# A change to a kernel

A Trainium2 kernel in raw Bass. Each change is traced through the code before it is run; then its result is given, and at the end why.

## The inputs

The reference program's inputs, by name, type and shape:

~~~text
x: float32 [3125, 256]
src: int32 [53125]
dst: int32 [53125]
edge_weight: float32 [53125]
L0_gnn_W0: float32 [128, 256]
L0_gnn_b0: float32 [128]
L0_gnn_W1: float32 [128, 128]
L0_gnn_b1: float32 [128]
L0_mix_wq: float32 [256, 256]
L0_mix_wk: float32 [256, 256]
L0_mix_wv: float32 [256, 256]
L0_mix_wo: float32 [256, 256]
L0_mix_bo: float32 [256]
L0_mix_ln_k_g: float32 [64]
L0_mix_ln_k_b: float32 [64]
L0_mix_ln_v_g: float32 [64]
L0_mix_ln_v_b: float32 [64]
L0_ffn_gate_w: float32 [256, 8]
L0_ffn_gate_b: float32 [8]
L0_ffn_w1: float32 [8, 256, 1024]
L0_ffn_b1: float32 [8, 1024]
L0_ffn_w2: float32 [8, 1024, 256]
L0_ffn_b2: float32 [8, 256]
~~~

## The kernel

This version passes the check below. Parts that the changes do not touch are left out, as marked.

~~~python
from contextlib import ExitStack, contextmanager
import concourse.bass as bass
from concourse import mybir
from concourse.alu_op_type import AluOpType as ALU
F32 = mybir.dt.float32
BF16 = mybir.dt.bfloat16
F16 = mybir.dt.float16
I32 = mybir.dt.int32
ACT = mybir.ActivationFunctionType
AX_X = mybir.AxisListType.X
ds = bass.ds
N = 3125
E = 53125
D = 256
H = 128
P = 128
NT = 25
NE = 8
CAPX = 489
XS = 512
F = 1024
NH = 8
HD = 64
FMAX = 3.4028234663852886e38
LAST = N - (NT - 1) * P
NP = NT * P
NR = 25
NG = NT * NR
CAP = P
EP = 125
# ... lines 31 to 42 stand in the diff
def ge(eng, semaphore, value):
    if not isinstance(value, int) or value > 0:
        eng.wait_ge(semaphore, value)
def tiles(eng, step):
    for j in range(SLOTS):
        step(j, j)
    with eng.Fori(1, NT // SLOTS) as i:
        for s in range(SLOTS):
            step(i * SLOTS + s, s)
def tiles_ahead(eng, ahead, step):
    ahead(0, 0)
    for j in range(SLOTS):
        ahead(j + 1, (j + 1) % SLOTS)
        step(j, j)
    with eng.Fori(1, NT // SLOTS - 1) as i:
        for s in range(SLOTS):
            ahead(i * SLOTS + s + 1, (s + 1) % SLOTS)
            step(i * SLOTS + s, s)
    for s in range(SLOTS):
        j = NT - SLOTS + s
        if j + 1 < NT:
            ahead(j + 1, (s + 1) % SLOTS)
        step(j, s)
def straight_ahead(ahead, step):
    ahead(0, 0)
    for j in range(NT):
        if j + 1 < NT:
            ahead(j + 1, (j + 1) % SLOTS)
        step(j, j % SLOTS)
def graph_program(nc, a, out):
    ctx = ExitStack()
    with ctx:
        def sb(name, shape, dt=F32):
            return ctx.enter_context(nc.sbuf_tensor(name, shape, dt))
        def sem(name):
            return ctx.enter_context(nc.semaphore(name))
        def dram(name, shape, dt=F32):
            return nc.dram_tensor(name, shape, dt, kind="Internal").ap()
        rec_dram = dram("rec_dram", [CAP * NG, 4])
        adj_dram = dram("adj_dram", [NT, P, NP])
        xbuf_dram = dram("xbuf_dram", [NE * XS, D])
        ybuf_dram = dram("ybuf_dram", [NE * XS, D])
        X1 = sb("X1", [P, NT, D])
        XN = sb("XN", [P, NT, D])
        HT = sb("HT", [P, 2, NP])
        ADJ = sb("ADJ", [P, SLOTS, NP])
        P01 = sb("P01", [P, NT, D])
        Y = sb("Y", [P, NT, H])
        stage = sb("stage", [P, SLOTS, D])
        p01 = P01[:, :, :].rearrange("p t d -> p (t d)")
        src_i = p01[0:EP, 0:ET].bitcast(I32)
        dst_i = p01[0:EP, ET:2 * ET].bitcast(I32)
        val = p01[0:EP, 2 * ET:3 * ET]
        srcf = p01[0:EP, 3 * ET:4 * ET]
        dstf = p01[0:EP, 4 * ET:5 * ET]
        quo = p01[0:EP, 5 * ET:6 * ET]
        key = p01[0:EP, 6 * ET:6 * ET + ET + 2]
        pos_all = p01[0:EP, 7 * ET + 2:8 * ET + 2]
        rec = p01[0:EP, 8 * ET + 2:12 * ET + 2].rearrange("p (t f) -> p t f", f=4)
# ... lines 102 to 109 stand in the diff
        iota_n = sb("iota_n", [P, P])
        ones_f = sb("ones_f", [P, P])
        ident = sb("ident", [P, P])
        before_f = sb("before_f", [P, P])
        before = sb("before", [P, P], BF16)
        upto = sb("upto", [P, P])
        notbefore = sb("notbefore", [P, P], BF16)
        ones_b = sb("ones_b", [P, P], BF16)
        pos5 = sb("pos5", [EP, 2, B5])
        idx5 = sb("idx5", [EP, 2, B5], I32)
        rec5 = sb("rec5", [EP, 2, B5, 4])
        dummy = sb("carrier", [P, 4])
        work = sb("work", [P, SLOTS, D])
        ohc = work[:, :, 0:P]
        ohr = work[:, :, P:2 * P]
        idx_all = dst_i
        big_all = srcf
        low_all = dstf
        pmax = sb("pmax", [EP, 1])
# ... lines 129 to 134 stand in the diff
        W0_n = htf[:, 1536:1792]
        W1_n = htf[:, 1792:1920]
        b1_n = htf[0:NE, 1920:2944]
        wkvT = htf[:, 2944:3968].rearrange("p (c n) -> p c n", c=2)
        wq_n = p01[:, 5104:5616].rearrange("p (r n) -> p r n", r=2)
        woT = p01[:, 5616:6128].rearrange("p (r n) -> p r n", r=2)
        W0T = sb("W0T", [P, 2, H])
        W1T = sb("W1T", [P, H])
        b1T = sb("b1T", [P, F // P, NE])
        gate_w = sb("gate_w", [P, 2, NE])
        rows = sb("rows", [1, 2 * D + NE + 2 * D])
        bo_r = rows[:, 0:D]
        gb1_r = rows[:, D:D + H]
        gate_b = rows[:, D + H:D + H + NE]
        vg_r = rows[:, 2 * D + NE:2 * D + NE + HD]
        vb_r = rows[:, 2 * D + NE + HD:2 * D + NE + 2 * HD]
        cols = sb("cols", [P, 4])
        gvb = sb("gvb", [P, 2, HD])
        hm = sb("hm", [P, 2, NH])
        KC = adjf[:, 0:NT * 512].rearrange("p (t n) -> p t n", t=NT)
        sq = adjf[:, NT * 512:NT * 512 + SLOTS * 512].rearrange("p (s n) -> p s n", s=SLOTS)
        hvar = sb("hvar", [P, NT * NH])
        hrs = sb("hrs", [P, NT * NH])
        hta = adjf[:, NT * 512 + SLOTS * 512:NT * 512 + SLOTS * 512 + NT * NH]
        khat = sq
# ... lines 160 to 167 left out
        LG = yf[:, 0:NT * NE].rearrange("p (t e) -> p t e", e=NE)
        OH8 = yf[:, NT * NE:2 * NT * NE].rearrange("p (t e) -> p t e", e=NE)
        ta8 = kvp[:, :, :].rearrange("p a b -> p (a b)")[:, 0:NT * NE].rearrange("p (t e) -> p t e", e=NE)
        tb8 = M[:, 0, 0:NT * NE].rearrange("p (t e) -> p t e", e=NE)
        tc8 = M[:, 1, 0:NT * NE].rearrange("p (t e) -> p t e", e=NE)
        rt = yf[:, 2 * NT * NE:3 * NT * NE].rearrange("p (a t) -> p a t", t=NT)
# ... lines 174 to 186 left out
        zpad = sb("zpad", [P, 1])
# ... lines 188 to 190 left out
        nanm = work[:, 0:2, :].bitcast(I32)
        bst = sb("bst", [P, NT, 6])
        lnm = sb("lnm", [P, NT])
        lnr = sb("lnr", [P, NT])
        lna = sb("lna", [P, NT])
        lnb = sb("lnb", [P, NT])
        ps = ctx.enter_context(nc.psum_tensor("ps", [P, 8, 512], F32))
        s_edge = sem("s_edge")
        s_x = sem("s_x")
        s_zero = sem("s_zero")
        s_recz = sem("s_recz")
        s_const = sem("s_const")
        s_constv = sem("s_constv")
        s_dve = sem("s_dve")
# ... lines 205 to 208 left out
        s_rec = sem("s_rec")
        s_prep = sem("s_prep")
        s_scat = [sem(f"s_scat{i}") for i in range(2)]
# ... lines 212 to 220 left out
        s_xn = sem("s_xn")
        s_stats = sem("s_stats")
        s_var = sem("s_var")
        s_root = sem("s_root")
        s_carry = sem("s_carry")
        s_tile = sem("s_tile")
# ... lines 227 to 236 stand in the diff
        s_sq = sem("s_sq")
        s_hred = sem("s_hred")
        s_hvar = sem("s_hvar")
        s_hroot = sem("s_hroot")
        s_khat = sem("s_khat")
        s_kvt = sem("s_kvt")
        s_kvp = sem("s_kvp")
# ... lines 244 to 273 left out
        s_max = sem("s_max")
# ... lines 275 to 303 left out
        def _(sp):
            sp.dma_start(src_i, a["src"].rearrange("(p t) -> p t", t=ET)).then_inc(s_edge, 16)
            sp.dma_start(dst_i, a["dst"].rearrange("(p t) -> p t", t=ET)).then_inc(s_edge, 16)
# ... lines 307 to 309 left out
            for dst, src in ((wk_n, half("L0_mix_wk")), (wv_n, half("L0_mix_wv")), (wo_n, half("L0_mix_wo")), (wq_n[:, :, :], half("L0_mix_wq")),
# ... lines 311 to 318 left out
                sp.dma_start(dst, src).then_inc(s_w, 16)
            sp.wait_ge(s_zero, 3)
            sp.dma_start(rec_dram.rearrange("(s g) f -> s (g f)", g=NG), zeros).then_inc(s_recz, 16)
            sp.dma_start(X1[:, 0:NT - 1, :], a["x"][0:(NT - 1) * P, :].rearrange("(j p) d -> p j d", p=P)).then_inc(s_x, 16)
            sp.wait_ge(s_const, 6)
            sp.dma_start(X1[0:LAST, NT - 1, :], a["x"][(NT - 1) * P:N, :]).then_inc(s_x, 16)
            for i in range(4):
                sp.dma_start(xbuf_dram.rearrange("(p c) d -> p (c d)", p=P)[:, i * 2048:(i + 1) * 2048], zeros[:, 0:2048]).then_inc(s_xz, 16)
            sp.wait_ge(s_scat[0], 16 * B5 * ((NB + 1) // 2))
            sp.wait_ge(s_scat[1], 16 * B5 * (NB // 2))
            sp.dma_start(recL.rearrange("p g f -> p (g f)"), rec_dram.rearrange("(s g) f -> s (g f)", g=NG)).then_inc(s_recl, 16)
# ... lines 330 to 339 left out
            with more_rounds(sp) as k:
                sp.wait_ge(m_zero, k)
                sp.dma_start(rec_dram.rearrange("(s g) f -> s (g f)", g=NG), zeros).then_inc(m_clear, 16)
                sp.wait_ge(m_scat, 16 * ET)
                sp.dma_start(recL.rearrange("p g f -> p (g f)"), rec_dram.rearrange("(s g) f -> s (g f)", g=NG)).then_inc(m_recl, 16)
# ... lines 345 to 362 left out
            for l in (0, 1):
# ... lines 364 to 375 left out
                tiles(sp, load)
# ... lines 377 to 391 left out
            with sp.Fori(0, NE // 2 - 1) as i:
# ... lines 393 to 396 left out
            for s in range(2):
                ystore(NE - 2 + s, s)
            for j in range(NT):
                sp.wait_ge(s_fin, j + 1)
                n = P if j < NT - 1 else LAST
                sp.dma_start(out[j * P:j * P + n, :], XN[0:n, j, :]).then_inc(s_out, 16)
            sp.wait_ge(s_odd, 1)
            with sp.If(sp.value_load(odd[0:1, 0:1], min_val=0, max_val=1) > 0):
                for j in range(NT):
                    n = P if j < NT - 1 else LAST
                    sp.wait_ge(s_fixed, j + 1)
                    sp.dma_start(out[j * P:j * P + n, :], XN[0:n, j, :]).then_inc(s_again, 16)
                sp.wait_ge(s_again, 16 * NT)
            sp.wait_ge(s_out, 16 * NT)
# ... lines 411 to 417 stand in the diff
            gp.wait_ge(s_const, 2)
            gp.affine_select(out=before_f[:, :], in_=ones_f[:, :], compare_op=ALU.is_gt, fill=0.0,
                             base=0, pattern=[[1, P]], channel_multiplier=-1).then_inc(s_const, 1)
            gp.affine_select(out=ident[:, :], in_=ones_f[:, :], compare_op=ALU.is_equal, fill=0.0,
                             base=0, pattern=[[1, P]], channel_multiplier=-1).then_inc(s_const, 1)
            gp.affine_select(out=upto[:, :], in_=ones_f[:, :], compare_op=ALU.is_ge, fill=0.0,
                             base=0, pattern=[[1, P]], channel_multiplier=-1).then_inc(s_const, 1)
            gp.memset(X1[:, NT - 1, :], 0.0).then_inc(s_const, 1)
            gp.wait_ge(s_recz, 16)
            gp.wait_ge(s_zero, 3)
            def scatter(b, q):
                gp.wait_ge(s_idx, b + 1)
                gp.wait_ge(s_rec, b + 1)
# ... lines 431 to 433 left out
                for i in range(B5):
                    gp.indirect_dma_start(rec_dram[:, :], bass.IndirectOffsetOnAxis(ap=idx5[:, q, i:i + 1], axis=0),
                                          rec5[:, q, i, :], None, bounds_check=CAP * NG - 1, oob_is_err=False).then_inc(s_scat[q], 16)
            scatter(0, 0)
            with gp.Fori(0, NB // 2) as m:
# ... lines 439 to 443 left out
            with more_rounds(gp) as k:
# ... lines 445 to 449 left out
                with gp.Fori(0, NB) as b:
                    batch = k * NB + b - NB
                    gp.tensor_copy(idx5[:, 0, :], idx_all[:, ds(b * B5, B5)]).then_inc(m_copy, 1)
                    gp.tensor_copy(rec5[:, 0, :, :], rec[:, ds(b * B5, B5), :]).then_inc(m_copy, 1)
                    gp.wait_ge(m_copy, batch * 2 + 2)
                    gp.tensor_tensor(dummy[:, 0:1], dummy[:, 1:2], dummy[:, 2:3], ALU.add).then_inc(m_own, 1)
                    for i in range(B5):
                        gp.indirect_dma_start(rec_dram[:, :], bass.IndirectOffsetOnAxis(ap=idx5[:, 0, i:i + 1], axis=0),
                                              rec5[:, 0, i, :], None, bounds_check=CAP * NG - 1, oob_is_err=False).then_inc(m_scat, 16)
                    gp.wait_ge(m_scat, b * (16 * B5) + 16 * B5)
# ... lines 460 to 465 left out
            for j in range(NT):
                n = P if j < NT - 1 else LAST
                gp.indirect_dma_start(xbuf_dram[:, :], bass.IndirectOffsetOnAxis(ap=sidx[0:n, j:j + 1], axis=0),
                                      XN[0:n, j, :], None, bounds_check=NE * XS - 1, oob_is_err=False).then_inc(s_disp, 16)
            for s in range(2):
                gp.wait_ge(s_yst[s], 16 * NE // 2)
# ... lines 472 to 476 left out
        def _(act):
            act.wait_ge(s_prep, 1)
            def batch(b, q, first):
                if not first:
                    act.wait_ge(s_scat[q], 16 * B5 * ((b - q) // 2) if isinstance(b, int) else first_wait(b, q))
                nc.scalar.copy(rec5[:, q, :, :], rec[:, ds(b * B5, B5), :]).then_inc(s_rec, 1)
# ... lines 483 to 503 stand in the diff
                g0, g1 = PARTS[c][0:2]
                act.wait_ge(s_hot, (j * len(PARTS) + c) * 2 + 1)
                act.sem_inc(m_carry, 1)
                for g in range(g0 + DW, g1):
                    nc.scalar.activation(bc[k][:, g, :], bc[k][:, g, :], ACT.Copy, scale=recL[:, ds(j * NR + g, 1), 2]).then_inc(s_wgt, 1)
            def evac(j, slot, c, first):
                if c == 0 and not first:
                    act.wait_ge(s_ast[slot], (j - slot) * 8)
                for q in range(*PARTS[c][2:4]):
                    w = min(4, NR - 4 * q)
                    act.wait_ge(s_bmm, j * NR + 4 * q + w)
                    dst = ADJ[:, slot, :].rearrange("p (r g) -> p r g", g=NR)[:, :, 4 * q:4 * q + w]
                    nc.scalar.copy(dst, ps[:, q, 0:w * P].rearrange("p (g r) -> p r g", r=P)).then_inc(s_bev, 1)
            def both(j, slot, first):
                for c in range(len(PARTS)):
                    if not (isinstance(j, int) and j == NT - 1):
                        weigh(j + 1, 1 - slot, c)
                    evac(j, slot, c, first)
# ... lines 522 to 525 left out
            with act.Fori(1, NT // 2) as i:
# ... lines 527 to 529 left out
            act.wait_ge(s_xn, NT)
            for half in range(2):
                def st(j, slot, first):
                    if not (first and half == 0):
                        act.wait_ge(s_tile, half * NT + j - SLOTS + 1)
                    nc.scalar.copy(stage[:, slot, :], XN[:, ds(j, 1), :].rearrange("p a d -> p (a d)")).then_inc(s_stage, 1)
                for j in range(SLOTS):
                    st(j, j, True)
                with act.Fori(1, NT // SLOTS) as i:
# ... lines 539 to 541 left out
                for dd in range(2):
                    for q in range(4):
                        c = (half * 4 + q) * CHUNK
                        nc.scalar.copy(HT[:, dd, c:c + CHUNK], ps[:, dd * 4 + q, 0:CHUNK]).then_inc(s_acc, 1)
# ... lines 546 to 551 left out
            def tanh0(j, s):
                act.wait_ge(s_sum[0], j + 1)
                nc.scalar.activation(work[:, s, 0:H], work[:, s, 0:H], ACT.Tanh).then_inc(s_tanh[0], 1)
            for l in (0, 1):
                def st(j, s):
                    if l == 0:
                        if isinstance(j, int):
                            act.wait_ge(phase["hn", "turned"], NT)
                            act.wait_ge(phase["hn", "read"], NT)
                        else:
                            act.wait_ge(s_zt[0], j - SLOTS + 1)
                        nc.scalar.copy(stage[:, s, 0:H], Y[:, ds(j, 1), :].rearrange("p a d -> p (a d)")).then_inc(s_stage, 1)
                    else:
                        if isinstance(j, int):
                            act.wait_ge(phase["sm0", "turned"], NT)
# ... lines 567 to 569 left out
                        nc.scalar.copy(stage[:, s, 0:H], P01[:, ds(j, 1), 0:H].rearrange("p a d -> p (a d)")).then_inc(s_stage, 1)
# ... lines 571 to 578 left out
                for q in range(8):
# ... lines 580 to 582 left out
                    else:
                        nc.scalar.copy(HT[:, 0, c:c + CHUNK], ps[:, q, 0:CHUNK]).then_inc(s_z[l], 1)
# ... lines 585 to 594 left out
            nc.scalar.activation(lnr[:, :], lnb[:, :], ACT.Sqrt).then_inc(s_root, 1)
            act.wait_ge(s_exp8, 1)
            nc.scalar.activation(ta8, tb8, ACT.Exp).then_inc(s_exp8, 1)
            def rows_out(e, s):
                for c in range(2):
                    act.wait_ge(s_xbt, 2 * e + c + 1)
                    nc.scalar.copy(xbT[:, s, c, :], ps[:, c, :]).then_inc(s_xbv, 1)
            def hidden(e):
                for f in range(8):
# ... lines 604 to 606 left out
                    nc.scalar.activation(hmT[:, f, 0:CAPX], ps[:, 2 + f % 3, 0:CAPX], ACT.Relu, bias=b1T[:, f, ds(e, 1)]).then_inc(s_hidv, 1)
# ... lines 608 to 617 left out
        def _(dve):
            v = nc.vector
            chain = [0]
            def link(ins):
                chain[0] += 1
                ins.then_inc(s_dve, 1)
                dve.wait_ge(s_dve, chain[0])
            def norm_scale(n):
                me, se, mo, so = bst[:, :, 1], bst[:, :, 2], bst[:, :, 4], bst[:, :, 5]
                link(v.tensor_tensor(lnm[:, :], me, mo, ALU.add))
                link(v.tensor_scalar(lnm[:, :], lnm[:, :], 0.5, None, ALU.mult))
                link(v.tensor_tensor(lna[:, :], me, mo, ALU.subtract))
                link(v.scalar_tensor_tensor(out=lna[:, :], in0=lna[:, :], scalar=0.25, in1=lna[:, :], op0=ALU.mult, op1=ALU.mult))
                link(v.tensor_tensor(lnb[:, :], se, so, ALU.add))
                link(v.scalar_tensor_tensor(out=lnb[:, :], in0=lnb[:, :], scalar=1.0 / D, in1=lna[:, :], op0=ALU.mult, op1=ALU.add))
                v.tensor_scalar(lnb[:, :], lnb[:, :], EPS, None, ALU.add).then_inc(s_var, 1)
                dve.wait_ge(s_root, n + 1)
                link(v.reciprocal(lna[:, :], lnr[:, :]))
                link(v.tensor_tensor(lna[:, :], lna[:, :], lnb[:, :], ALU.mult))
                link(v.tensor_tensor(lnr[:, :], lnr[:, :], lna[:, :], ALU.add))
                link(v.tensor_scalar(lnr[:, :], lnr[:, :], 0.5, None, ALU.mult))
                link(v.reciprocal(lnr[:, :], lnr[:, :]))
# ... lines 640 to 645 left out
            link(v.tensor_scalar(quo, quo, MAGIC, MAGIC, ALU.add, ALU.subtract))
            link(v.scalar_tensor_tensor(out=rec[:, :, 0], in0=quo, scalar=-float(P), in1=dstf, op0=ALU.mult, op1=ALU.add))
            link(v.tensor_scalar(key[:, 0:ET], quo, float(NR), None, ALU.mult))
            link(v.tensor_scalar(quo, srcf, 1.0 / NR, 0.5 / NR - 0.5, ALU.mult, ALU.add))
            link(v.tensor_scalar(rec[:, :, 1], quo, MAGIC, MAGIC, ALU.add, ALU.subtract))
            link(v.scalar_tensor_tensor(out=quo, in0=rec[:, :, 1], scalar=-float(NR), in1=srcf, op0=ALU.mult, op1=ALU.add))
            link(v.tensor_tensor(key[:, 0:ET], key[:, 0:ET], quo, ALU.add))
            link(v.memset(key[:, ET:ET + 2], -1.0))
            link(v.tensor_copy(rec[:, :, 2], val))
            v.memset(rec[:, :, 3], 0.0).then_inc(s_prep, 1)
            dve.wait_ge(s_const, 6)
            link(v.tensor_copy(iota_g[:, :], iota_i))
            link(v.tensor_copy(iota_n[:, :], iota_i[:, 0:P]))
            link(v.tensor_copy(before[:, :], before_f[:, :]))
            link(v.tensor_scalar(notbefore[:, :], before_f[:, :], -1.0, 1.0, ALU.mult, ALU.add))
            v.tensor_copy(ones_b[:, :], ones_f[:, :]).then_inc(s_constv, 1)
            dve.wait_ge(s_zero, 3)
            def onehot(t, slot):
# ... lines 664 to 670 stand in the diff
            def slots(b, q, wait):
                if wait is not None:
                    dve.wait_ge(s_scat[q], wait)
                dve.wait_ge(s_rankrd, (b + 1) * B5)
                v.scalar_tensor_tensor(out=idx5[:, q, :], in0=pos5[:, q, :], scalar=float(NG),
                                       in1=key[:, ds(b * B5, B5)], op0=ALU.mult, op1=ALU.add).then_inc(s_idx, 1)
                v.tensor_copy(pos_all[:, ds(b * B5, B5)], pos5[:, q, :])
            onehot(0, 0)
            onehot(1, 1)
            for i in range(B5):
                rank(i, i, i % 2, 0)
            slots(0, 0, None)
            for i in range(B5):
                rank(B5 + i, i, (i + 1) % 2, 1)
            slots(1, 1, None)
# ... lines 686 to 698 stand in the diff
            dve.wait_ge(s_max, 2)
            link(v.tensor_reduce(prow[:, 0:1], ps[0:1, 7, 0:EP], AX_X, ALU.max))
# ... lines 701 to 743 stand in the diff
            dve.wait_ge(s_hroot, 1)
            link(v.reciprocal(hta, hrs[:, :]))
            link(v.tensor_tensor(hta, hta, hvar[:, :], ALU.mult))
            link(v.tensor_tensor(hrs[:, :], hrs[:, :], hta, ALU.add))
            link(v.tensor_scalar(hrs[:, :], hrs[:, :], 0.5, None, ALU.mult))
            link(v.reciprocal(hrs[:, :], hrs[:, :]))
            def normed(j, s):
                ge(dve, s_kvt, j - SLOTS + 1)
                v.tensor_tensor(khat[:, s, :].rearrange("p (h d) -> p h d", d=HD),
# ... lines 753 to 758 stand in the diff
                g_v = gvb[:, 0, :].unsqueeze(1).to_broadcast([P, 2, HD])
                b_v = gvb[:, 1, :].unsqueeze(1).to_broadcast([P, 2, HD])
                t = work[:, 0, 0:P].rearrange("p (h d) -> p h d", d=HD)
                u = work[:, 1, 0:P].rearrange("p (h d) -> p h d", d=HD)
                k2 = kvp[:, c, :].rearrange("p (h d) -> p h d", d=HD)
                link(v.tensor_tensor(k2, ps[:, 4 + c, 0:P].rearrange("p (h d) -> p h d", d=HD), g_v, ALU.mult))
# ... lines 765 to 774 left out
                link(v.memset(kvp[0:HD, c, HD:P], 0.0))
                link(v.memset(kvp[HD:P, c, 0:HD], 0.0))
            v.engine_nop().then_inc(s_kvp, 1)
            dve.wait_ge(s_t1, 1)
            v.tensor_copy(work[:, 0, :], ps[:, 0, 0:D])
            v.tensor_copy(work[:, 1, :], ps[:, 1, 0:D]).then_inc(s_t1v, 1)
# ... lines 781 to 783 left out
            def mixed(j, s):
                dve.wait_ge(phase["mixb", "prod"], j + 1)
                xj = X1[:, ds(j, 1), :].rearrange("p a d -> p (a d)")
                v.tensor_tensor(xj, xj, ps[:, 5 + s % 3, 0:D], ALU.add).then_inc(phase["mixb", "read"], 1)
            tiles_ahead(dve, turn("mixb"), mixed)
            dve.wait_ge(s_recl, 16)
            def pairs(j, k, first):
                for g0, g1, _, _ in PARTS:
                    if not first:
# ... lines 793 to 807 left out
            dve.wait_ge(s_bmm, NG)
            v.memset(HT[:, :, 8 * CHUNK:NP], 0.0).then_inc(s_tail, 1)
            dve.wait_ge(s_rounds, 1)
            with more_rounds(dve) as k:
# ... lines 812 to 814 left out
                v.scalar_tensor_tensor(out=low_all, in0=pos_all, scalar=float(NG), in1=key[:, 0:ET], op0=ALU.mult, op1=ALU.add).then_inc(m_dve, 1)
# ... lines 816 to 832 left out
            def hrow(j, s):
                dve.wait_ge(phase["hn", "turned"], j + 1)
                v.tensor_copy(XN[:, j, :], ps[:, s, 0:D])
                v.tensor_copy(Y[:, j, :], ps[:, s, D:D + H]).then_inc(phase["hn", "read"], 1)
            for j in range(NT):
                hrow(j, j % 7)
            for l in (0, 1):
                def mx(j, s):
                    dve.wait_ge(phase[f"sm{l}", "turned"], j + 1)
                    ge(dve, s_ex[l], j - SLOTS + 1)
                    v.tensor_reduce(nmx[:, s:s + 1], ps[:, s % 3, 0:H], AX_X, ALU.max, negate=True).then_inc(s_nm[l], 1)
                def scaled(j, s):
# ... lines 845 to 848 left out
                    if l == 0:
                        v.tensor_scalar(o, work[:, s, 0:H], rrec[:, s:s + 1], None, ALU.mult).then_inc(s_sm[0], 1)
# ... lines 851 to 855 left out
                if l == 0:
                    def summed(j, s):
# ... lines 858 to 861 left out
                        v.tensor_tensor(work[:, s, 0:H], P01[:, ds(j, 1), 0:H].rearrange("p a d -> p (a d)"),
                                        XN[:, ds(j, 1), 0:H].rearrange("p a d -> p (a d)"), ALU.add).then_inc(s_sum[0], 1)
                    def added0(j, s):
                        dve.wait_ge(s_tanh[0], j + 1)
                        xj = X1[:, ds(j, 1), 0:H].rearrange("p a d -> p (a d)")
                        v.tensor_tensor(xj, xj, work[:, s, 0:H], ALU.add).then_inc(s_x1h, 1)
# ... lines 868 to 872 left out
            def stats(j, s):
                dve.wait_ge(s_x1, j + 1)
                v.bn_stats(bst[:, ds(j, 1), :].rearrange("p a d -> p (a d)"), X1[:, ds(j, 1), :].rearrange("p a d -> p (a d)")).then_inc(s_stats, 1)
            dve.wait_ge(s_x1h, NT)
            tiles_ahead(dve, added, stats)
            dve.wait_ge(s_stats, 2 * NT)
            norm_scale(1)
            with dve.Fori(0, NT) as j:
                v.tensor_scalar(XN[:, ds(j, 1), :].rearrange("p a d -> p (a d)"), X1[:, ds(j, 1), :].rearrange("p a d -> p (a d)"),
                                lnm[:, ds(j, 1)], lnr[:, ds(j, 1)], ALU.subtract, ALU.mult).then_inc(s_xn2, 1)
            def logit(j, s):
                dve.wait_ge(phase["gate", "prod"], j + 1)
                v.tensor_copy(LG[:, ds(j, 1), :].rearrange("p a d -> p (a d)"), ps[:, 5 + s % 3, 0:NE]).then_inc(phase["gate", "read"], 1)
            tiles_ahead(dve, turn("gate"), logit)
            dve.wait_ge(phase["gate", "read"], NT)
# ... lines 888 to 937 left out
            for j in range(NT):
                n = P if j < NT - 1 else LAST
                dve.wait_ge(s_gat[j], 16)
                v.scalar_tensor_tensor(out=XN[0:n, j, :], in0=G[0:n, j, :], scalar=kp[0:n, j:j + 1], in1=X1[0:n, j, :],
# ... lines 942 to 944 left out
            v.tensor_reduce(check[:, :], sums[:, :], AX_X, ALU.add).then_inc(s_check, 1)
# ... lines 946 to 948 left out
            with dve.If(dve.value_load(odd[0:1, 0:1], min_val=0, max_val=1) > 0):
                dve.wait_ge(s_out, 16 * NT)
                for j in range(NT):
# ... lines 952 to 956 left out
                    link(v.copy_predicated(g, nanm[0:n, 0, :], big[0:n, :].to_broadcast([n, D])))
                    link(v.copy_predicated(g, nanm[0:n, 1, :], nbig[0:n, :].to_broadcast([n, D])))
                    link(v.tensor_tensor(nanm[0:n, 0, :], g, g, ALU.not_equal))
                    link(v.copy_predicated(g, nanm[0:n, 0, :], zpad[0:n, :].to_broadcast([n, D])))
                    v.tensor_tensor(XN[0:n, j, :], X1[0:n, j, :], g, ALU.add).then_inc(s_fixed, 1)
        @block.tensor
        def _(pe):
            pe.wait_ge(s_constv, 1)
            def ranks(t, i, par, first):
                acc = ps[0:EP, 2 * par:2 * par + 2, :].rearrange("p b n -> p (b n)")
                start = first and t < 2
                if not start:
                    pe.wait_ge(s_rankrd, t - 1)
                pe.wait_ge(s_oh, t + 1)
                for n, (lhs, s) in enumerate(((notbefore, (i - 2) % 5), (ones_b, (i - 1) % 5), (before, i % 5))):
                    for c0, c1 in ((0, 512), (512, NG)):
                        last = nc.tensor.matmul(acc[:, c0:c1], lhs[0:EP, 0:EP], oh[:, s, c0:c1],
                                                start=bool(start and n == 0), stop=True, skip_group_check=True)
# ... lines 975 to 983 stand in the diff
                for g in range(NR):
                    q, k = g // 4, g % 4
                    if g in starts:
                        c = starts.index(g)
                        pe.wait_ge(s_hot, (j * len(PARTS) + c) * 2 + 2)
                    if k == 0 and not first:
                        pe.wait_ge(s_bev, (j - 1) * 7 + q + 1)
                    if g >= starts[c] + DW:
                        weighed += 1
                        pe.wait_ge(s_wgt, j * (NR - DW * len(PARTS)) + weighed)
                    nc.tensor.matmul(ps[:, q, k * P:(k + 1) * P], bc[par][:, g, :], br[par][:, g, :], start=True, stop=True).then_inc(s_bmm, 1)
# ... lines 995 to 1016 stand in the diff
                    ge(pe, phase[tag, "xt"], j - SLOTS + 1)
                    flip(ps[:, s, 0:P], XN[:, j, 0:P])
                    flip(ps[:, s, P:2 * P], XN[:, j, P:2 * P]).then_inc(phase[tag, "turned"], 1)
                return step
            def product(tag, weight, width, bias, read):
                def step(j, s):
                    pe.wait_ge(phase[tag, "xt"], j + 1)
                    ge(pe, read, j - 1)
                    o = ps[:, 5 + s % 3, 0:width]
                    nc.tensor.matmul(o, work[:, s, 0:P], weight[:, 0, :], start=True, stop=False)
                    last = nc.tensor.matmul(o, work[:, s, P:2 * P], weight[:, 1, :], start=False, stop=bias is None)
                    if bias is not None:
# ... lines 1029 to 1036 stand in the diff
                for c in range(2):
                    kh = khat[:, s, c * P:(c + 1) * P]
                    nc.tensor.matmul(ps[:, 4 + c, 0:P], kh, khat[:, s, D + c * P:D + (c + 1) * P], start=first, stop=True, skip_group_check=True)
                    nc.tensor.matmul(ps[:, 2 + c, 0:1], kh, ones_f[:, 0:1], start=first, stop=True, skip_group_check=True)
                nc.tensor.matmul(ps[:, 6, 0:D], ones_f[:, :], khat[:, s, D:2 * D], start=first, stop=True, skip_group_check=True).then_inc(s_kvt, 1)
            tiles(pe, kvprod)
            pe.wait_ge(s_kvp, 1)
# ... lines 1044 to 1047 left out
            for i in range(2):
                for c in range(2):
                    last = nc.tensor.matmul(ps[:, 2 + i, 0:D], work[:, c, i * P:(i + 1) * P], woT[:, c, :], start=(c == 0), stop=(c == 1))
            last.then_inc(s_m, 1)
            pe.wait_ge(s_mv, 1)
            straight_ahead(turns("mixb", s_xn), product("mixb", M, D, bo_r, phase["mixb", "read"]))
            pe.wait_ge(phase["mixb", "read"], NT)
            blocks(0, 0, True)
            blocks(1, 1, False)
            with pe.Fori(1, NT // 2) as i:
# ... lines 1058 to 1061 left out
            with more_rounds(pe) as k:
                with pe.Fori(0, NG) as g:
                    block_n = k * NG + g - NG
# ... lines 1065 to 1067 left out
            def spmm1(half):
                def tile(j, slot, loaded, first):
                    pe.wait_ge(s_ald[slot], loaded)
                    pe.wait_ge(s_stage, half * NT + j + 1)
                    for dd in range(2):
                        for q in range(4):
                            last = nc.tensor.matmul(ps[:, dd * 4 + q, 0:CHUNK], stage[:, slot, dd * H:(dd + 1) * H],
                                                    ADJ[:, slot, q * CHUNK:(q + 1) * CHUNK], start=first, stop=True, skip_group_check=True)
                    last.then_inc(s_tile, 1)
# ... lines 1077 to 1090 left out
            for j in range(NT):
# ... lines 1092 to 1097 left out
                nc.tensor.matmul(ps[:, b, D:D + H], t[1], W0T[:, 1, :], start=False, stop=True, skip_group_check=True).then_inc(phase["hn", "turned"], 1)
            pe.wait_ge(phase["hn", "read"], NT)
            for l in (0, 1):
                def ztile(j, s):
# ... lines 1102 to 1104 left out
                    first = isinstance(j, int) and j == 0
# ... lines 1106 to 1115 left out
                for j in range(NT):
# ... lines 1117 to 1120 left out
                    if l == 0:
                        flip(o, t).then_inc(phase["sm0", "turned"], 1)
                    else:
                        nc.tensor.matmul(o, t, W1T[:, :], start=True, stop=False)
                        nc.tensor.matmul(o, ones_f[0:1, :], gb1_r, start=False, stop=True).then_inc(phase["sm1", "turned"], 1)
# ... lines 1126 to 1130 left out
            nc.tensor.matmul(ps[:, 1, 0:NT * NE], ones_f[:, :], oh8, start=True, stop=True).then_inc(s_cnt, 1)
# ... lines 1132 to 1170 left out
            nc.tensor.matmul(ps[0:1, 0, 0:1], check[:, :], ones_f[:, 0:1], start=True, stop=True).then_inc(s_check, 1)
# ... lines 1172 to 1188 left out
~~~

## The check

Each version is built for the chip and then run in the instruction-level simulator with its race detector on. The run must end, and the outputs must be finite and agree with the reference within bounds. A version can fail by a data race, a semaphore race, a deadlock, NaN or inf, wrong values, a read of memory that it has not written, or a refusal by the build. The simulator fills memory that was never written with NaN and refuses most reads of bytes that still belong to an earlier tile.

## Change 1, to the kernel above

~~~diff
--- before.py
+++ after.py
@@ -31,12 +31,14 @@
 ET = E // EP
 B5 = 5
 NB = ET // B5
+STATS_M = 1 + (NT - 1) // 3
+MIX_M = NB // 2 - NT
 OHW = NG
 MAGIC = float(1.5 * 2 ** 23)
 CHUNK = 391
 EPS = 1e-5
 NWL = 18
-NTR = 24
+NTR = 23
 PARTS = ((0, 8, 0, 2), (8, 16, 2, 4), (16, NR, 4, 7))
 DW = 3
 SLOTS = 5
@@ -102,8 +104,6 @@
         yf = Y[:, :, :].rearrange("p t d -> p (t d)")
         recL = yf[:, 0:NG * 4].rearrange("p (g f) -> p g f", f=4)
         adjf = ADJ[:, :, :].rearrange("p s n -> p (s n)")
-        oh = adjf[0:EP, 0:5 * 320].bitcast(BF16).rearrange("p (s n) -> p s n", s=5)
-        junk = adjf[0:EP, 1600:1600 + 5 * 320].bitcast(BF16).rearrange("p (s n) -> p s n", s=5)
         zeros = adjf[:, 3200:3200 + NG * 4]
         iota_i = adjf[:, 6400:6400 + 640].bitcast(I32)
         iota_g = sb("iota_g", [P, 640], F16)
@@ -129,6 +129,9 @@
         prow = sb("prow", [1, P])
         rounds = sb("rounds", [1, 1], I32)
         htf = HT[:, :, :].rearrange("p c n -> p (c n)")
+        ohf = htf[0:EP, 3968:5568]
+        oh = ohf.bitcast(BF16).rearrange("p (s n) -> p s n", s=5)
+        junk = htf[0:EP, 5568:6208].bitcast(BF16).rearrange("p (s n) -> p s n", s=2)
         wk_n = htf[:, 0:512].rearrange("p (r n) -> p r n", r=2)
         wv_n = htf[:, 512:1024].rearrange("p (r n) -> p r n", r=2)
         wo_n = htf[:, 1024:1536].rearrange("p (r n) -> p r n", r=2)
@@ -227,10 +230,12 @@
         s_acc = sem("s_acc")
         s_w = sem("s_w")
         s_wt = sem("s_wt")
+        s_wtc = sem("s_wtc")
         s_wtv = sem("s_wtv")
+        s_gv = sem("s_gv")
         s_xz = sem("s_xz")
         phase = {}
-        for tag, steps in (("mixa", "turned xt prod"), ("mixb", "turned xt prod read"), ("gate", "turned xt prod read"),
+        for tag, steps in (("mixa", "staged turned xt prod"), ("mixb", "turned xt prod read"), ("gate", "turned xt prod read"),
                            ("hn", "turned read"), ("sm0", "turned"), ("sm1", "turned")):
             for what in steps.split():
                 phase[tag, what] = sem(f"{tag}_{what}")
@@ -411,7 +416,7 @@
         @block.gpsimd
         def _(gp):
             gp.memset(zeros, 0.0).then_inc(s_zero, 1)
-            gp.memset(adjf[0:EP, 0:1600], 0.0).then_inc(s_zero, 1)
+            gp.memset(ohf, 0.0).then_inc(s_zero, 1)
             gp.memset(dummy[:, :], 0.0).then_inc(s_zero, 1)
             gp.iota(iota_i, pattern=[[1, 640]], base=0, channel_multiplier=0).then_inc(s_const, 1)
             gp.memset(ones_f[:, :], 1.0).then_inc(s_const, 1)
@@ -483,21 +488,40 @@
             batch(0, 0, True)
             batch(1, 1, True)
             batch(2, 0, False)
-            with act.Fori(1, NB // 2) as m:
-                for k, q in ((1, 1), (2, 0)):
-                    act.wait_ge(s_scat[q], (m + (1 if q == 0 else 0)) * (16 * B5))
-                    nc.scalar.copy(rec5[:, q, :, :], rec[:, ds((m * 2 + k) * B5, B5), :]).then_inc(s_rec, 1)
+            act.wait_ge(s_wt, NTR)
+            for to, bank in ((wkvT[:, 0, :], ps[:, 4, :]), (wkvT[:, 1, :], ps[:, 5, :]),
+                             (woT, ps[:, 6, :].rearrange("p (r n) -> p r n", r=2)), (W0T[:, :, :], ps[:, 7, 0:2 * P].rearrange("p (r n) -> p r n", r=2)),
+                             (W1T[:, :], ps[:, 7, 2 * P:3 * P]), (b1T[:, :, :], ps[:, 7, 3 * P:3 * P + 64].rearrange("p (f e) -> p f e", e=NE))):
+                nc.scalar.copy(to, bank).then_inc(s_wtc, 1)
+            def record(m, k, q):
+                act.wait_ge(s_scat[q], (m + (1 if q == 0 else 0)) * (16 * B5))
+                nc.scalar.copy(rec5[:, q, :, :], rec[:, ds((m * 2 + k) * B5, B5), :]).then_inc(s_rec, 1)
+            with act.Fori(1, STATS_M) as m:
+                record(m, 1, 1)
+                record(m, 2, 0)
             act.wait_ge(s_var, 1)
             nc.scalar.activation(lnr[:, :], lnb[:, :], ACT.Sqrt).then_inc(s_root, 1)
-            def kv(j, s):
-                act.wait_ge(phase["mixa", "prod"], j + 1)
-                bank = ps[:, 5 + s % 3, :]
-                nc.scalar.copy(KC[:, ds(j, 1), :].rearrange("p a d -> p (a d)"), bank)
-                ge(act, s_hred, j - SLOTS + 1)
-                nc.scalar.activation(sq[:, s, :], bank, ACT.Square).then_inc(s_sq, 1)
+            with act.Fori(STATS_M, MIX_M) as m:
+                record(m, 1, 1)
+                record(m, 2, 0)
+            act.wait_ge(s_constv, 1)
             act.wait_ge(s_recz, 16)
             act.wait_ge(s_xz, 64)
-            tiles(act, kv)
+            def kv(j, first):
+                nc.scalar.copy(stage[:, 0, :], XN[:, ds(j, 1), :].rearrange("p a d -> p (a d)")).then_inc(phase["mixa", "staged"], 1)
+                record(j + MIX_M, 1, 1)
+                act.wait_ge(phase["mixa", "turned"], j + 1)
+                nc.scalar.copy(work[:, 0, :], ps[:, 4, 0:D]).then_inc(phase["mixa", "xt"], 1)
+                record(j + MIX_M, 2, 0)
+                act.wait_ge(phase["mixa", "prod"], j + 1)
+                nc.scalar.copy(KC[:, ds(j, 1), :].rearrange("p a d -> p (a d)"), ps[:, 5, :])
+                if not first:
+                    act.wait_ge(s_hred, j)
+                nc.scalar.activation(sq[:, 0, :], ps[:, 5, :], ACT.Square).then_inc(s_sq, 1)
+            act.wait_ge(s_xn, NT)
+            kv(0, True)
+            with act.Fori(1, NT) as j:
+                kv(j, False)
             act.wait_ge(s_hvar, 1)
             nc.scalar.activation(hrs[:, :], hvar[:, :], ACT.Sqrt).then_inc(s_hroot, 1)
             def weigh(j, k, c):
@@ -664,7 +688,7 @@
                 v.tensor_scalar(oh[:, slot, 0:NG], iota_g[0:EP, 0:NG], key[:, ds(t, 1)], None, ALU.is_equal).then_inc(s_oh, 1)
             def rank(t, i, par, q):
                 dve.wait_ge(s_rank, t + 1)
-                v.tensor_tensor_reduce(out=junk[:, i % 5, 0:NG], in0=ps[0:EP, 2 * par:2 * par + 2, :].rearrange("p b n -> p (b n)")[:, 0:NG],
+                v.tensor_tensor_reduce(out=junk[:, par, 0:NG], in0=ps[0:EP, 2 * par:2 * par + 2, :].rearrange("p b n -> p (b n)")[:, 0:NG],
                                        in1=oh[:, i % 5, 0:NG], scale=1.0, scalar=0.0, op0=ALU.mult, op1=ALU.add,
                                        accum_out=pos5[:, q, i % 5:i % 5 + 1]).then_inc(s_rankrd, 1)
                 onehot(t + 2, (i + 2) % 5)
@@ -686,13 +710,47 @@
             for i in range(B5):
                 rank(2 * B5 + i, i, i % 2, 0)
             slots(2, 0, 16 * B5)
-            with dve.Fori(1, NB // 2) as m:
+            def body(m, between):
                 for i in range(B5):
                     rank(m * 10 + 5 + i, i, (1 + i) % 2, 1)
+                    if i % 2 == 1:
+                        between(i // 2)
                 slots(m * 2 + 1, 1, m * (16 * B5))
                 for i in range(B5):
                     rank(m * 10 + 10 + i, i, i % 2, 0)
+                    if i == 2:
+                        between(2)
                 slots(m * 2 + 2, 0, (m + 1) * (16 * B5))
+            def tile(t, j):
+                return t[:, ds(j, 1), :].rearrange("p a d -> p (a d)")
+            def take_stats(j):
+                v.bn_stats(tile(bst, j), tile(X1, j)).then_inc(s_stats, 1)
+            def norm(j):
+                v.tensor_scalar(tile(XN, j), tile(X1, j), lnm[:, ds(j, 1)], lnr[:, ds(j, 1)], ALU.subtract, ALU.mult).then_inc(s_xn, 1)
+            dve.wait_ge(s_x, 32)
+            with dve.Fori(1, STATS_M) as m:
+                body(m, lambda n: take_stats(m * 3 - 3 + n))
+            take_stats(NT - 1)
+            dve.wait_ge(s_wtc, 6)
+            for c in range(2):
+                link(v.tensor_reduce(hm[:, c, :], wkvT[:, c, :].rearrange("p (h d) -> p h d", d=HD), AX_X, ALU.add))
+                link(v.tensor_scalar(hm[:, c, :], hm[:, c, :], 1.0 / HD, None, ALU.mult))
+                w = wkvT[:, c, :].rearrange("p (h d) -> p h d", d=HD)
+                link(v.tensor_tensor(w, w, hm[:, c, :].unsqueeze(2).to_broadcast([P, NH, HD]), ALU.subtract))
+            v.memset(zpad[:, :], 0.0).then_inc(s_wtv, 1)
+            dve.wait_ge(s_stats, NT)
+            norm_scale(0)
+            with dve.Fori(STATS_M, MIX_M) as m:
+                body(m, lambda n: norm((m - STATS_M) * 3 + n))
+            for j in range((MIX_M - STATS_M) * 3, NT):
+                norm(j)
+            def hsum(j):
+                dve.wait_ge(s_sq, j + 1)
+                v.tensor_reduce(hvar[:, ds(j * NH, NH)], sq[:, 0, :].rearrange("p (h d) -> p h d", d=HD), AX_X, ALU.add).then_inc(s_hred, 1)
+            body(MIX_M, lambda n: None)
+            with dve.Fori(1, NT) as j:
+                body(j + MIX_M, lambda n: hsum(j - 1) if n == 1 else None)
+            hsum(NT - 1)
             dve.wait_ge(s_rankrd, ET)
             link(v.engine_nop())
             v.tensor_reduce(pmax[:, :], pos_all, AX_X, ALU.max).then_inc(s_max, 1)
@@ -701,43 +759,12 @@
             link(v.tensor_scalar(prow[:, 0:1], prow[:, 0:1], 1.0 / CAP, 0.5 / CAP + 0.5, ALU.mult, ALU.add))
             link(v.tensor_scalar(prow[:, 0:1], prow[:, 0:1], MAGIC, MAGIC, ALU.add, ALU.subtract))
             v.tensor_copy(rounds[:, :], prow[:, 0:1]).then_inc(s_rounds, 1)
-            dve.wait_ge(s_x, 32)
-            dve.wait_ge(s_const, 6)
-            with dve.Fori(0, NT) as j:
-                v.bn_stats(bst[:, ds(j, 1), :].rearrange("p a d -> p (a d)"), X1[:, ds(j, 1), :].rearrange("p a d -> p (a d)")).then_inc(s_stats, 1)
-            dve.wait_ge(s_stats, NT)
-            norm_scale(0)
-            with dve.Fori(0, NT) as j:
-                v.tensor_scalar(XN[:, ds(j, 1), :].rearrange("p a d -> p (a d)"), X1[:, ds(j, 1), :].rearrange("p a d -> p (a d)"),
-                                lnm[:, ds(j, 1)], lnr[:, ds(j, 1)], ALU.subtract, ALU.mult).then_inc(s_xn, 1)
-            def col(n):
-                return ps[:, n // 4, (n % 4) * P:(n % 4 + 1) * P]
-            dve.wait_ge(s_wt, NTR)
-            link(v.tensor_copy(wkvT[:, 0, :], ps[:, 0, :]))
-            link(v.tensor_copy(wkvT[:, 1, :], ps[:, 1, :]))
-            v.tensor_copy(woT[:, 0, :], ps[:, 2, 0:D])
-            v.tensor_copy(woT[:, 1, :], ps[:, 2, D:2 * D])
-            v.tensor_copy(W0T[:, 0, :], ps[:, 3, 0:P])
-            v.tensor_copy(W0T[:, 1, :], ps[:, 3, P:2 * P])
-            link(v.tensor_copy(W1T[:, :], ps[:, 3, 2 * P:3 * P]))
-            link(v.tensor_copy(b1T[:, :, :], ps[:, 4, 0:64].rearrange("p (f e) -> p f e", e=NE)))
-            link(v.tensor_copy(gvb[:, :, :], ps[:, 4, 64:64 + 2 * HD].rearrange("p (a e) -> p a e", e=HD)))
-            for c in range(2):
-                link(v.tensor_reduce(hm[:, c, :], wkvT[:, c, :].rearrange("p (h d) -> p h d", d=HD), AX_X, ALU.add))
-                link(v.tensor_scalar(hm[:, c, :], hm[:, c, :], 1.0 / HD, None, ALU.mult))
-                w = wkvT[:, c, :].rearrange("p (h d) -> p h d", d=HD)
-                link(v.tensor_tensor(w, w, hm[:, c, :].unsqueeze(2).to_broadcast([P, NH, HD]), ALU.subtract))
-            v.memset(zpad[:, :], 0.0).then_inc(s_wtv, 1)
             def turn(tag):
                 def step(j, s):
                     dve.wait_ge(phase[tag, "turned"], j + 1)
                     ge(dve, phase[tag, "prod"], j - SLOTS + 1)
                     v.tensor_copy(work[:, s, :], ps[:, s, 0:D]).then_inc(phase[tag, "xt"], 1)
                 return step
-            def hsum(j, s):
-                dve.wait_ge(s_sq, j + 1)
-                v.tensor_reduce(hvar[:, ds(j * NH, NH)], sq[:, s, :].rearrange("p (h d) -> p h d", d=HD), AX_X, ALU.add).then_inc(s_hred, 1)
-            tiles_ahead(dve, turn("mixa"), hsum)
             dve.wait_ge(s_hred, NT)
             link(v.tensor_scalar(hvar[:, :], hvar[:, :], 1.0 / HD, EPS, ALU.mult, ALU.add))
             v.engine_nop().then_inc(s_hvar, 1)
@@ -753,6 +780,8 @@
                                 KC[:, ds(j, 1), :].rearrange("p a (h d) -> p (a h) d", d=HD),
                                 hrs[:, ds(j * NH, NH)].unsqueeze(2).to_broadcast([P, NH, HD]), ALU.mult).then_inc(s_khat, 1)
             tiles(dve, normed)
+            dve.wait_ge(s_gv, 1)
+            link(v.tensor_copy(gvb[:, :, :], ps[:, 7, 2 * P:2 * P + 2 * HD].rearrange("p (a e) -> p a e", e=HD)))
             dve.wait_ge(s_kvt, NT)
             for c in range(2):
                 sv = ps[:, 6, c * P:(c + 1) * P].rearrange("p (h d) -> p h d", d=HD)
@@ -975,9 +1004,40 @@
                 last.then_inc(s_rank, 1)
             for t in range(3 * B5):
                 ranks(t, t % 5, t % 2, True)
-            with pe.Fori(1, NB // 2) as m:
+            def flip(dst, src, n=P):
+                return nc.tensor.transpose(dst, src, ident[0:n, 0:n])
+            pe.wait_ge(s_w, 16 * NWL)
+            for w, name in enumerate((wk_n, wv_n)):
+                for r in range(2):
+                    for c in range(2):
+                        flip(ps[:, 4 + c, w * D + r * P:w * D + (r + 1) * P], name[:, r, c * P:(c + 1) * P]).then_inc(s_wt, 1)
+            for r in range(2):
+                for c in range(2):
+                    flip(ps[:, 6, c * D + r * P:c * D + (r + 1) * P], wo_n[:, r, c * P:(c + 1) * P]).then_inc(s_wt, 1)
+            for c in range(2):
+                flip(ps[:, 7, c * P:(c + 1) * P], W0_n[:, c * P:(c + 1) * P]).then_inc(s_wt, 1)
+            flip(ps[:, 7, 2 * P:3 * P], W1_n).then_inc(s_wt, 1)
+            for f in range(8):
+                flip(ps[:, 7, 3 * P + f * NE:3 * P + (f + 1) * NE], b1_n[:, f * P:(f + 1) * P], NE).then_inc(s_wt, 1)
+            with pe.Fori(1, MIX_M) as m:
                 for i in range(10):
                     ranks(m * 10 + 5 + i, i % 5, (1 + i) % 2, False)
+            pe.wait_ge(s_wtv, 1)
+            def kv(j, first):
+                for i in range(10):
+                    ranks((j + MIX_M) * 10 + 5 + i, i % 5, (1 + i) % 2, False)
+                    if i == 4:
+                        pe.wait_ge(phase["mixa", "staged"], j + 1)
+                        flip(ps[:, 4, 0:P], stage[:, 0, 0:P])
+                        flip(ps[:, 4, P:2 * P], stage[:, 0, P:2 * P]).then_inc(phase["mixa", "turned"], 1)
+                pe.wait_ge(phase["mixa", "xt"], j + 1)
+                if not first:
+                    pe.wait_ge(s_sq, j)
+                nc.tensor.matmul(ps[:, 5, :], work[:, 0, 0:P], wkvT[:, 0, :], start=True, stop=False)
+                nc.tensor.matmul(ps[:, 5, :], work[:, 0, P:2 * P], wkvT[:, 1, :], start=False, stop=True).then_inc(phase["mixa", "prod"], 1)
+            kv(0, True)
+            with pe.Fori(1, NT) as j:
+                kv(j, False)
             def blocks(j, par, first):
                 starts = [part[0] for part in PARTS]
                 weighed = 0
@@ -995,22 +1055,7 @@
             pe.wait_ge(s_rankrd, ET)
             pe.wait_ge(s_max, 1)
             nc.tensor.transpose(ps[0:1, 7, 0:EP], pmax[:, :], ident[0:EP, 0:EP]).then_inc(s_max, 1)
-            pe.wait_ge(s_w, 16 * NWL)
-            def flip(dst, src, n=P):
-                return nc.tensor.transpose(dst, src, ident[0:n, 0:n])
-            for w, name in enumerate((wk_n, wv_n)):
-                for r in range(2):
-                    for c in range(2):
-                        flip(ps[:, c, w * D + r * P:w * D + (r + 1) * P], name[:, r, c * P:(c + 1) * P]).then_inc(s_wt, 1)
-            for r in range(2):
-                for c in range(2):
-                    flip(ps[:, 2, c * D + r * P:c * D + (r + 1) * P], wo_n[:, r, c * P:(c + 1) * P]).then_inc(s_wt, 1)
-            for c in range(2):
-                flip(ps[:, 3, c * P:(c + 1) * P], W0_n[:, c * P:(c + 1) * P]).then_inc(s_wt, 1)
-            flip(ps[:, 3, 2 * P:3 * P], W1_n).then_inc(s_wt, 1)
-            for f in range(8):
-                flip(ps[:, 4, f * NE:(f + 1) * NE], b1_n[:, f * P:(f + 1) * P], NE).then_inc(s_wt, 1)
-            nc.tensor.matmul(ps[:, 4, 64:64 + 2 * HD], ones_f[0:1, :], rows[:, 2 * D + NE:2 * D + NE + 2 * HD], start=True, stop=True).then_inc(s_wt, 1)
+            nc.tensor.matmul(ps[:, 7, 2 * P:2 * P + 2 * HD], ones_f[0:1, :], rows[:, 2 * D + NE:2 * D + NE + 2 * HD], start=True, stop=True).then_inc(s_gv, 1)
             def turns(tag, ready):
                 def step(j, s):
                     pe.wait_ge(ready, j + 1)
@@ -1029,8 +1074,6 @@
                         last = nc.tensor.matmul(o, ones_f[0:1, :], bias, start=False, stop=True)
                     last.then_inc(phase[tag, "prod"], 1)
                 return step
-            pe.wait_ge(s_wtv, 1)
-            straight_ahead(turns("mixa", s_xn), product("mixa", wkvT, 2 * D, None, s_sq))
             def kvprod(j, s):
                 pe.wait_ge(s_khat, j + 1)
                 first = isinstance(j, int) and j == 0
~~~

### Trace

1. Hunks. ET=425, NB=85, NB//2=42, NG=625.
- Constants: STATS_M=9, MIX_M=17, NTR 24→23.
- `oh`, `junk` leave `adjf` for `htf`; `junk` has 2 slots; gp memsets `ohf`.
- New semaphores `s_wtc`, `s_gv`, `mixa_staged`.
- act: copies banks 4–7 into the weights; record loop split; new `kv` on `stage[:,0]`, `work[:,0]`, `sq[:,0]`, banks 4, 5.
- dve `rank`: `junk[:, par]`.
- dve: stats, centring, `norm`, `hsum` move between ranks; old blocks go; `gvb` comes from bank 7 after `s_gv`.
- pe: flips move early into banks 4–7; new `kv`; the `gvb` matmul goes to bank 7; `straight_ahead` for mixa goes.

2. Layout. `htf` holds 2·3200=6400 floats. `wkvT` ends at 3968, `oh` covers 3968:5568 (5×640 bf16), `junk` 5568:6208 (2×640 bf16). No overlap, in bounds. `ohf` is zeroed before dve's `wait_ge(s_zero, 3)`. KC is `adjf` 0:12800 and `sq` 12800:15360. KC covers `zeros` and `iota_i`: act waits `s_constv` 1, `s_recz` 16 and `s_xz` 64 before `kv`, which closes those reads for round one. `woT` is `p01` 5616:6128, above `rec` (ends 5102). No allocation is added.

3. Counts. Flips: 8+4+2+1+8=23=NTR. Act copies: 6, matching `wait_ge(s_wtc, 6)`. Bank 7: W0 0:256, W1 256:384, b1 384:448. Stats: m=1..8 gives tiles 0..23, plus tile 24, so 25. Norm: m=9..16 gives 0..23, then `range(24, 25)`. Trips: pe 1..16, then j+17=17..41; act and dve the same, so t ends at 424. `between` fires at i=1, i=3, then i==2; `hsum(j-1)` fires once per trip. All totals agree.

4. Can the early part deadlock? Act waits `s_wt` 23 after batch 2. Pe flips after rank 14 and need only `s_w`, whose DMAs precede sp's waits. Dve waits `s_x` 32 after `slots(2)`; sp needs `s_zero` 3 and `s_const` 6 from gp, both early. Dve needs `s_wtc` 6, sent before act's loop. Act waits `s_var` after records to batch 18; dve finishes m=8 needing scatters of batches 15, 16, whose records exist. Dve waits `s_root` 1, sent next by act. `s_xn` 25 arrives after dve's m=16, needing scatters to batch 32. No cycle.

5. Can `kv` deadlock? Take m=j+17. `record(m,1,1)` needs the scatter of batch 2m−1, `record(m,2,0)` that of 2m. Pe's first five ranks are batch 2m+1, then the flip needs `staged` j+1, issued by act without a wait. Dve's `slots(2m+1)` needs scatter 2m−1 and `slots(2m+2)` scatter 2m, both recorded in act's trip m−1. `hsum(j-1)` waits `s_sq` j, from act's trip j−1, needing `prod` j from pe's trip j−1. Pe waits `s_sq` j at the end of trip j; act's Square j−1 needs `s_hred` j−1, issued in dve's trip j−1. Every wait points to an earlier position, at j=0, 12 and 24 alike.

6. PSUM banks 4–7. Ranks use banks 0–3 only. The first flip to bank 4 in `kv` follows `wait_ge(s_wtv, 1)`, behind `s_wtc` 6. Flip j into bank 4 follows pe's wait on `xt` j, the completion of act's read j−1. Bank 5 write j follows `s_sq` j; that increment is on the Square, behind the KC copy of the same bank in act's FIFO. The Trainium skill, page "PSUM — Partial Sum Buffer", states that ScalarE's queue is strict FIFO and engine-attached increments fire at completion.

7. Single-slot SBUF buffers. `stage[:,0]` write j follows act's wait on `turned` j. `work[:,0]` write j follows `prod` j. `sq[:,0]` write j follows `s_hred` j. `wkvT` is written by act, centred by dve after `s_wtc`, read by pe after `s_wtv`; dve's `link` orders the subtract. `XN` reads follow `s_xn` 25. Later, `normed` overwrites `sq` as `khat` after `s_hroot`, which follows `s_hred` 25; KC's last copy sits ahead of Square 24 on act. Dve's later `work` writes follow `s_kvt`, after all pe `kv`. Each is closed by a wait.

8. Is `junk[:, par]` rewritten unordered? Rank t and t−2 share a slot. Dve's rank t waits `s_rank` t+1; pe's rank t waited `s_rankrd` t−1, the completion of dve's rank t−2. That chain orders the writes.

9. `lnm`, `lnr`, `bst`, `X1`. `norm` follows the final `link(reciprocal)`. `norm_scale(0)` follows `s_stats` 25. X1's memset precedes the last DMA through `s_const` 6, so the dropped dve wait is covered by `s_x` 32.

10. Bank 7 at the end. Pe issues `transpose(ps[0:1, 7, 0:EP], pmax...)` incrementing `s_max` to 2, and directly after it, with no wait, `matmul(ps[:, 7, 2*P:2*P+2*HD], ...)` incrementing `s_gv`. Dve does `wait_ge(s_max, 2)` and then `tensor_reduce(prow[:, 0:1], ps[0:1, 7, 0:EP], ...)`. Is the read ordered against the matmul? Dve has waited only for the transpose; `s_gv` is waited much later, after `tiles(dve, normed)`. Pe has no wait on the read, since `s_rounds` or `s_dve` does not stand between the two lines. Columns 0:125 and 256:384 are disjoint, but both touch bank 7, quadrant 0 (the matmul writes 128 partitions). The Trainium skill, page "PSUM — Partial Sum Buffer", says a TensorE write and a VectorE read on one bank and quadrant collide even at disjoint columns. In the old code this matmul targeted bank 4, and nothing touched bank 7 until later mixa products behind waits. This pair is unordered on every schedule.

11. The `gvb` read of bank 7. It follows `s_gv` 1. `kvprod` writes banks 2–6, not 7. The next bank 7 write in printed lines is mixb's product at s=2, behind `s_kvp` and `s_mv`; `s_kvp` follows the linked copy. Its data survives, as dve's reduce only reads. `ps[0:1,7]` transposing follows act's bank 7 copies through `s_wtv`.

12. Remaining places. `kvprod` bank 4, 5 writes follow `s_khat`, behind `s_hroot` and act's reads. Banks 2, 3 follow `wait_ge(s_rankrd, ET)`. The HT tail memset over `junk` follows all ranks on dve. Lines setting `m_zero` and the middle of `turns` are left out. Act reading PSUM and writing fp32 SBUF is legal.

13. Weighing. Counts, deadlock and slot reuse close on printed waits. The one open fault is step 10: the `gvb` matmul into bank 7 against dve's reduce of `ps[0:1, 7, 0:EP]`, with no semaphore path either way. The bytes differ, so the doubt is whether the detector works per bank; a bank conflict counts as a race in the check. The forecast is a data race at that point.

Verdict before the run: it fails with a data race (chance of passing: 22 in 100).

### Result

The version failed with a data race.

~~~text
PsumBankConflict: PSUM bank conflict (core 0): DVE READ(ps) and the earlier PE WRITE(ps) both use PSUM bank 7, partitions 0-31, and nothing orders them: the earlier instruction is PE instruction #2675 and engine DVE is only synchronized with PE instructions through #2674.
Prior Instruction I-6180 :  PE Matmult out=[dt.float32@ps_set+3840:[[4096, 128], [1, 128]]] in=[dt.float32@rows_set+520:[[1032, 1], [1, 128]], dt.float32@ones_f_set:[[128, 1], [1, 128]]] start_tensor_calc=True stop_tensor_calc=True tile_size=(32, 128) tile_position=(0, 0)  update:S[s_gv]++1
Current Instruction I-3345 : DVE TensorReduce wait:S[s_max]>=2 out=[dt.float32@prow_set:[[128, 1], [1, 1]]] in=[dt.float32@ps_set+3584:[[4096, 1], [1, 125]]] op=AluOpType.max axis=AxisListType.X  update:S[s_dve]++1
~~~

## Trying a fix

Step 10 found it: PE #2675 (I-6180) is the `gvb` matmul into bank 7, and I-3345 is the reduce of `pmax`'s transpose. `s_max`>=2 reaches only PE #2674. Issuing the matmul before that transpose puts both bank 7 writes behind the existing wait.

~~~diff
--- before.py
+++ after.py
@@ -1055,6 +1055,6 @@
             pe.wait_ge(s_rankrd, ET)
             pe.wait_ge(s_max, 1)
+            nc.tensor.matmul(ps[:, 7, 2 * P:2 * P + 2 * HD], ones_f[0:1, :], rows[:, 2 * D + NE:2 * D + NE + 2 * HD], start=True, stop=True).then_inc(s_gv, 1)
             nc.tensor.transpose(ps[0:1, 7, 0:EP], pmax[:, :], ident[0:EP, 0:EP]).then_inc(s_max, 1)
-            nc.tensor.matmul(ps[:, 7, 2 * P:2 * P + 2 * HD], ones_f[0:1, :], rows[:, 2 * D + NE:2 * D + NE + 2 * HD], start=True, stop=True).then_inc(s_gv, 1)
             def turns(tag, ready):
                 def step(j, s):
~~~

The matmul now completes before the transpose that raises `s_max` to 2, so dve's reduce follows both writes. Columns 0:125 and 256:384 are disjoint, neither product accumulates, and clearing bits leaves data intact. Act's old bank 7 reads are closed through `s_wtv`. No wait or count changes, so no deadlock is added. What remains is a later fault that the first one hid, perhaps beside left-out lines; the printed orderings make a pass likely. Chance of passing: 83 in 100.

The patched version passed the check.

The pass confirms that program order on PE plus dve's unchanged `wait_ge(s_max, 2)` orders the pair; the patched version was not run on a chip. The patch cures the fault: it adds no wait, gives up no part of the change, and only swaps two neighbouring instructions. A `pe.wait_ge(s_rounds, 1)` between the lines in their old order would likely also do, but would hold PE for dve's whole chain behind the reduce.

## Why change 1 failed

The rule is the one step 10 cited: two engines on one bank and 32-partition quadrant need a semaphore order, even at disjoint columns. The Trainium skill, page "TensorE: Matmul & The Clock Gate", adds that matmuls end in program order and that a transpose is a matmul. Before the change this matmul wrote bank 4, away from the reduce.

A chip would be exposed too (not run): if the two overlap, the PSUM page gives a collision error and possibly wrong data for the reader, here the value behind `rounds`.

The trace in hindsight. Step 10 decided it, naming the pair, the bank and quadrant 0. The message settles step 13's doubt: the detector works per bank and partition range.

Step 4 holds in "after records to batch 18": act's last trip m=8 records 17 and 18; the counts of steps 2, 3 and 5 also recount correctly. Step 12 is false in "The HT tail memset over `junk`": `HT[:, :, 8 * CHUNK:NP]` covers `htf` 3128:3200 and 6328:6400, so it misses `junk` (5568:6208) and overlaps `wkvT` (2944:3968); the slip did not bear on the verdict. Step 12 is also false in listing "the middle of `turns`" as left out: the last `turns` line of the diff, `pe.wait_ge(ready, j + 1)`, is line 1016, and the kernel's printed lines go on at 1017 with `ge(pe, phase[tag, "xt"], j - SLOTS + 1)`. Step 10 holds in "nothing touched bank 7 until later mixa products behind waits": `5 + s % 3` reaches 7 at s=2, behind `pe.wait_ge(s_wtv, 1)`.

Step 4's order of the `s_w` DMAs and step 11 rested partly on left-out lines. The patched version closes no other fault, and the trace named none.

To carry over. When a matmul's output moves to another PSUM bank, list the other engines' reads of that bank and quadrant, and check that each read is ordered against the moved matmul, for example: the reader waits on a semaphore raised by that matmul or by a later matmul or transpose, or PE waits for the read's completion before it issues the matmul. Disjoint columns do not protect the pair.
